# A change to a kernel

A Trainium2 kernel in raw Bass. Each change is traced through the code before it is run; then its result is given, and at the end why.

## The inputs

From the reference program:

~~~python
kernel_name = 'mk_seq_postln_d4_jaxref_r8_5e3ff8'
~~~

The reference program's inputs, by name, type and shape:

~~~text
L0_attn_hidden_states: float32 [1, 1024, 512]
L0_attn_up_w: float32 [128, 512]
L0_attn_gate_w: float32 [128, 512]
L0_attn_local_point: float32 [128]
L0_attn_local_approx_output: float32 [512, 128]
L0_attn_fuse_weight: float32 [512, 128, 6]
L0_attn_discount_factor: float32 [6]
L0_attn_ffn_gate_w: float32 [1248, 512]
L0_attn_ffn_up_w: float32 [1248, 512]
L0_attn_ffn_down_w: float32 [512, 1248]
L0_ffn_W_org: float32 [512, 512]
L0_ffn_lora_down: float32 [8, 512, 64]
L0_ffn_lora_up: float32 [8, 64, 512]
L0_ffn_lora_keys: float32 [8, 128]
L0_ffn_Wq: float32 [128, 512]
L1_attn_weight_qkv: float32 [6144, 512]
L1_attn_weight_proj: float32 [512, 4096]
L1_ffn_gate_w: int32 [512, 1792]
L1_ffn_gate_z: int32 [4, 1792]
L1_ffn_gate_s: float32 [4, 1792]
L1_ffn_up_w: int32 [512, 1792]
L1_ffn_up_z: int32 [4, 1792]
L1_ffn_up_s: float32 [4, 1792]
L1_ffn_down_w: int32 [1792, 512]
L1_ffn_down_z: int32 [14, 512]
L1_ffn_down_s: float32 [14, 512]
L2_attn_Win: float32 [64, 512]
L2_attn_bin: float32 [64]
L2_attn_ln1_w: float32 [4, 64]
L2_attn_ln1_b: float32 [4, 64]
L2_attn_phz_re: float32 [4, 64]
L2_attn_phz_im: float32 [4, 64]
L2_attn_lc_re: float32 [4, 64]
L2_attn_lc_im: float32 [4, 64]
L2_attn_sc_lin: float32 [4, 64]
L2_attn_ln2_w: float32 [4, 64]
L2_attn_ln2_b: float32 [4, 64]
L2_attn_W1: float32 [4, 256, 64]
L2_attn_b1: float32 [4, 256]
L2_attn_W2: float32 [4, 64, 256]
L2_attn_b2: float32 [4, 64]
L2_attn_lnl_w: float32 [64]
L2_attn_lnl_b: float32 [64]
L2_attn_Wout: float32 [512, 64]
L2_attn_bout: float32 [512]
L2_ffn_W_base: float32 [512, 512]
L2_ffn_b_base: float32 [512]
L2_ffn_A: float32 [64, 512]
L2_ffn_B: float32 [512, 64]
L2_ffn_WL: float32 [64, 512]
L2_ffn_WR: float32 [512, 64]
L3_attn_wq_w: float32 [512, 512]
L3_attn_wq_b: float32 [512]
L3_attn_wk_w: float32 [16, 512]
L3_attn_wk_b: float32 [16]
L3_attn_wv_w: float32 [16, 512]
L3_attn_wv_b: float32 [16]
L3_attn_wo_w: float32 [512, 512]
L3_attn_wo_b: float32 [512]
L3_ffn_w_gate: int32 [1376, 512]
L3_ffn_w_up: int32 [1376, 512]
L3_ffn_w_down: int32 [512, 1376]
L3_ffn_scale_gate: float32 []
L3_ffn_scale_up: float32 []
L3_ffn_scale_down: float32 []
~~~

## The kernel

This version passes the check below. Parts that the changes do not touch are left out, as marked.

~~~python
from contextlib import ExitStack
import numpy as np
import concourse.bass as bass
from concourse import mybir
F32 = mybir.dt.float32
F32R = mybir.dt.float32r
BF16 = mybir.dt.bfloat16
I32 = mybir.dt.int32
ALU = mybir.AluOpType
ACT = mybir.ActivationFunctionType
AX = mybir.AxisListType
P = 128
TOK = 1024
DIM = 512
NT = TOK // P
KC = DIM // P
HALF = 512
EPS = 1e-5
FFN_COUNTERS = ("x_hi", "x_lo", "w_hi", "w_lo", "gate_done", "up_done", "gated", "product", "wd_hi", "wd_lo",
                "h_hi", "h_lo", "h_used", "dequantised")
class Chip:
    def __init__(self, nc, ctx):
        self.nc, self.ctx = nc, ctx
        self.x_tok = self.sb("x_tok", [P, NT, DIM], F32)
        self.x_feat = self.sb("x_feat", [P, KC, TOK], F32)
        self.ident = self.sb("ident", [P, P], F32)
        self.stats = self.sb("ln_stats", [P, NT, 6], F32)
        self.mean_var = self.sb("ln_mean_var", [P, NT, 2], F32)
# ... lines 29 to 36 left out
        psum = ctx.enter_context(nc.psum_tensor("psum", [P, 8, 512], F32))
        self.bank = [psum[:, i, :] for i in range(8)]
    def sb(self, name, shape, dt, ctx=None):
        return (ctx or self.ctx).enter_context(self.nc.sbuf_tensor(name, shape, dt))
    def sem(self, name):
        return self.ctx.enter_context(self.nc.semaphore(name))
class Tail:
    NAMES = ("out_ready", "out_taken", "ln_step", "var_ready", "std_ready", "normed", "transposed", "feat_ready")
    def __init__(self, chip, out_bank, tr_bank, last=False):
        self.c, self.out_bank, self.tr_bank, self.last = chip, out_bank, tr_bank, last
        (self.out_ready, self.out_taken, self.ln_step, self.var_ready, self.std_ready, self.normed,
         self.transposed, self.feat_ready) = chip.tail_sems
        self.base = NT * chip.tails
        chip.tails += 1
# ... lines 51 to 53 left out
        def step(ins):
            c.ln_count += 1
            ins.then_inc(self.ln_step, 1)
            dve.wait_ge(self.ln_step, c.ln_count)
# ... lines 58 to 71 left out
    def act_std(self, act, t):
        c, nc = self.c, self.c.nc
        act.wait_ge(self.var_ready, self.base + t + 1)
        nc.scalar.activation(c.std[:, t:t + 1], c.mean_var[:, t, 1:2], ACT.Sqrt,
                             bias=c.eps[:, 0:1]).then_inc(self.std_ready, 1)
    def act_copy(self, act, t):
        c, nc = self.c, self.c.nc
        act.wait_ge(self.transposed, self.base + t + 1)
        src = self.tr_bank[t % 2][:, :].rearrange("p (k n) -> p k n", k=KC)
        nc.scalar.copy(c.x_feat[:, :, t * P:(t + 1) * P], src).then_inc(self.feat_ready, 1)
    def act(self, act):
        for t in range(NT):
            self.act_std(act, t)
            if t and not self.last:
                self.act_copy(act, t - 1)
        if not self.last:
            self.act_copy(act, NT - 1)
            act.wait_ge(self.feat_ready, self.base + NT)
    def pe(self, pe, t):
        c, nc = self.c, self.c.nc
        if self.last:
            return
        pe.wait_ge(self.normed, self.base + t + 1)
        if t + self.base >= 2:
            pe.wait_ge(self.feat_ready, self.base + t - 1)
        for k in range(KC):
            ins = nc.tensor.transpose(self.tr_bank[t % 2][:, k * P:(k + 1) * P],
                                      c.x_tok[:, t, k * P:(k + 1) * P], c.ident[:, :])
        ins.then_inc(self.transposed, 1)
def each_tile(eng, tiles, body):
    body(0, 0, True)
    body(1, 1, True)
    if tiles >= 4:
        with eng.Fori(1, tiles // 2) as i:
            body(2 * i, 0, False)
            body(2 * i + 1, 1, False)
    if tiles % 2:
        body(tiles - 1, 0, False)
def setup(c):
# ... lines 111 to 113 left out
    with nc.Block() as block:
        @block.gpsimd
        def _(pool):
            nc.gpsimd.memset(c.eps[:, :], EPS)
            nc.gpsimd.memset(c.ident[:, :], 0.0).then_inc(zeroed, 1)
            pool.wait_ge(zeroed, 1)
            nc.gpsimd.affine_select(out=c.ident[:, :], in_=c.ident[:, :], compare_op=ALU.not_equal, fill=1.0,
                                    base=0, pattern=[[-1, P]], channel_multiplier=1).then_inc(ready, 1)
            pool.wait_ge(ready, 1)
PASSES = ((0, 0), (0, 1), (1, 0))
class FfnFront:
    UP = 2 * KC * P
    def __init__(self, c, name, weights, zeros=None, scales=None, scale=None, down_too=True):
        self.c, self.scope, self.name = c, ExitStack(), name
        self.weights, self.zeros, self.scales, self.scale = weights, zeros, scales, scale
# ... lines 129 to 140 left out
    def load_tile(self, sp, f, slot):
        sp.dma_start(self.raw[:, slot, :], self.weights[f]).then_inc(self.loaded[slot], 16)
    def load_zeros_scales(self, sp, f):
        sp.dma_start(self.z_int[:, :], self.zeros[f].partition_broadcast(P)).then_inc(self.zs_loaded, 16)
        sp.dma_start(self.s_all[:, :], self.scales[f].partition_broadcast(P)).then_inc(self.zs_loaded, 16)
    def load_first(self, sp):
        self.load_tile(sp, 0, 0)
        if self.zeros is not None:
            self.load_zeros_scales(sp, 0)
        if self.scale is not None:
            for i, one in enumerate(self.scale):
                sp.dma_start(self.sc[:, i:i + 1], one.partition_broadcast(P)).then_inc(self.scale_loaded, 16)
        self.load_tile(sp, 1, 1)
def swiglu(c, front, down=None, last=None, x_loaded=None, first_loads=None, extra_loads=None,
# ... lines 155 to 161 left out
    with ExitStack() as own:
        def sb(n, shape, dt, scope=own):
            return c.sb(f"{name}_{n}", shape, dt, scope)
        def sem(n):
            return c.sem(f"{name}_{n}")
# ... lines 167 to 208 left out
        def split_w_down(engine, g, part):
            for f in groups[g]:
                if part == 0:
                    nc.scalar.copy(wd[:, 0, f, :], w_down[:, f, :]).then_inc(wd_hi, 1)
                else:
                    engine.wait_ge(wd_hi, base["wd_hi"] + f + 1)
                    nc.vector.tensor_tensor(wd[:, 1, f, :], w_down[:, f, :], wd[:, 0, f, :].bitcast(F32),
                                            ALU.subtract).then_inc(wd_lo, 1)
        with nc.Block() as block:
            if table is not None:
                @block.gpsimd
                def _(pool):
                    pool.wait_ge(x_lo, base["x_lo"] + 2)
                    table.pool(pool, lambda pool, f: pool.wait_ge(product, base["product"] + 2 * f + 2))
# ... lines 223 to 227 left out
                def load(f, slot, first):
                    if not first:
                        sp.wait_ge(w_lo, base["w_lo"] + f - 1)
                        front.load_tile(sp, f, slot)
                    if zeros is not None and not (first and slot == 0):
                        sp.wait_ge(zs_used, f)
                        front.load_zeros_scales(sp, f)
                    if first and slot == 1 and extra_loads is not None:
                        extra_loads(sp)
                    if first and slot == 1 and not quantised:
                        sp.dma_start(w_down[:, :, :], down).then_inc(down_loaded, 16)
# ... lines 239 to 303 left out
            def _(act):
                def split_x(half):
                    cols = slice(half * HALF, (half + 1) * HALF)
                    if x_loaded is not None:
                        act.wait_ge(x_loaded[half], 16)
                    nc.scalar.copy(x[:, 0, :, cols], c.x_feat[:, :, cols]).then_inc(x_hi, 1)
                def split_w_up(f, slot, first):
                    if quantised:
                        act.wait_ge(dequantised, base["dequantised"] + f + 1)
                    else:
                        act.wait_ge(loaded[slot], base["loaded"][slot] + 8 * (f - slot) + 16)
                    if not first:
                        act.wait_ge(up_done, base["up_done"] + 2 * f - 2)
                    nc.scalar.copy(w_up[:, slot, 0, :], stage[:, slot, 0:up_width]).then_inc(w_hi, 1)
                def silu(f, fresh=False):
                    for half in range(2):
                        act.wait_ge(gate_done, base["gate_done"] + 2 * f + half + 1)
                        if not (fresh and half == 0):
                            act.wait_ge(product, base["product"] + 2 * f + half)
                        nc.scalar.activation(gate[:, :], g_bank[half][:, :], ACT.Silu).then_inc(gated, 1)
                def tile(f, slot, first):
                    silu(f, first and slot == 0)
                    split_w_up(f + 2, slot, False)
                split_x(0)
                split_w_up(0, 0, True)
                split_x(1)
                split_w_up(1, 1, True)
                if extra_act is not None:
                    extra_act(act)
# ... lines 333 to 356 left out
            def _(dve):
                if scale is not None:
                    dve.wait_ge(scale_loaded, 16 * len(scale))
                def split_x(half):
                    dve.wait_ge(x_hi, base["x_hi"] + half + 1)
                    cols = slice(half * HALF, (half + 1) * HALF)
                    nc.vector.tensor_tensor(x[:, 1, :, cols], c.x_feat[:, :, cols], x[:, 0, :, cols].bitcast(F32),
                                            ALU.subtract).then_inc(x_lo, 1)
# ... lines 365 to 389 left out
                def multiply(f):
                    for half in range(2):
                        dve.wait_ge(gated, base["gated"] + 2 * f + half + 1)
                        dve.wait_ge(up_done, base["up_done"] + 2 * f + half + 1)
                        nc.vector.tensor_tensor(hidden[:, f, half * HALF:(half + 1) * HALF], gate[:, :],
                                                u_bank[half][:, :], ALU.mult).then_inc(product, 1)
                def tile(f, slot, first):
                    multiply(f)
                    split_w_up(f + 2, slot, False)
                split_w_up(0, 0, True)
                split_x(1)
                split_w_up(1, 1, True)
                if extra_dve is not None:
                    extra_dve(dve)
# ... lines 404 to 410 left out
                for t in range(NT):
# ... lines 412 to 414 left out
                    if t + 2 < NT:
                        split_h(dve, t + 2, 0, 1)
    for counter, times in (("x_hi", 2), ("x_lo", 2), ("w_hi", tiles), ("w_lo", tiles), ("gate_done", 2 * tiles),
                           ("up_done", 2 * tiles), ("gated", 2 * tiles), ("product", 2 * tiles),
                           ("wd_hi", tiles), ("wd_lo", tiles), ("h_hi", 2 * NT), ("h_lo", 2 * NT),
                           ("h_used", NT), ("dequantised", tiles if quantised else 0)):
        base[counter] += times
    for slot in range(2):
        base["loaded"][slot] += 16 * len(range(slot, tiles, 2))
def gradient_ffn(c, a):
    nc = c.nc
    G, GRAD_ORDER_MIN, THD = 6, 4, 2.5
    with ExitStack() as own:
        def sb(n, shape):
            return c.sb(f"series_{n}", shape, F32, own)
# ... lines 430 to 441 left out
        def stream(sp):
            sp.dma_start(w_proj[:, :, :, :], a["L0_proj"]).then_inc(proj_loaded, 16)
            for half in range(2):
                cols = slice(half * HALF, (half + 1) * HALF)
                sp.dma_start(c.x_feat[:, :, cols], a["x_feat"].rearrange("(k p) n -> p k n", p=P)[:, :, cols])\
                    .then_inc(x_loaded[half], 16)
        def loads(sp):
            sp.dma_start(point[:, :], a["L0_point"]).then_inc(small_loaded, 16)
            sp.dma_start(disc[:, :], a["L0_disc"].partition_broadcast(P)).then_inc(small_loaded, 16)
            sp.dma_start(w_fuse[:, :, :], a["L0_fuse"]).then_inc(fuse_loaded, 16)
            sp.dma_start(c.x_tok[:, :, :], a["x_tok"].rearrange("(t p) n -> p t n", p=P)).then_inc(tok_loaded, 16)
        def project(pe):
            pe.wait_ge(proj_loaded, 16)
            for half in range(2):
                pe.wait_ge(x_loaded[half], 16)
                for which in range(2):
                    for k in range(KC):
                        ins = nc.tensor.matmul(c.bank[4 + 2 * which + half][:, :], w_proj[:, which, k, :],
                                               c.x_feat[:, k, half * HALF:(half + 1) * HALF],
                                               start=k == 0, stop=k == KC - 1)
            ins.then_inc(projected, 1)
        def series(pe, t, bank):
            if t == 0:
                pe.wait_ge(fuse_loaded, 16)
                pe.wait_ge(step, G + 5)
            for m in range(G + 1):
                nc.tensor.matmul(bank[:, :], terms[:, m, t * P:(t + 1) * P], w_fuse[:, m, :],
                                 start=m == 0, stop=False)
        def ratios(act):
            act.wait_ge(diff_ready, 2)
            nc.scalar.activation(ratio[:, :], diff[:, :], ACT.Exp).then_inc(ratio_ready, 1)
        def make_terms(dve):
            count = 0
            def then(ins):
                nonlocal count
                count += 1
                ins.then_inc(step, 1)
                dve.wait_ge(step, count)
# ... lines 480 to 501 left out
def product_tiles(c, pe, tail, w, t, chunks=KC):
    nc = c.nc
    if t + tail.base >= 2:
        pe.wait_ge(tail.out_taken, tail.base + t - 1)
    for k in range(chunks):
        ins = nc.tensor.matmul(tail.out_bank[t % 2][:, :], c.x_feat[:, k, t * P:(t + 1) * P], w[:, k, :],
                               start=k == 0, stop=k == chunks - 1)
    ins.then_inc(tail.out_ready, 1)
def lora_then_single_key(c, a, load_ahead):
    nc = c.nc
    E, R, K = 8, 64, P
    RC = E * R // P
    KV, PER, SLOTS = 8, 4, 3
    with ExitStack() as own:
        def sb(n, shape):
            return c.sb(f"lora_{n}", shape, F32, own)
        def sem(n):
            return c.sem(f"lora_{n}")
# ... lines 520 to 536 left out
        COEFF_STEP = 6
        with nc.Block() as block:
            @block.sync
            def _(sp):
# ... lines 541 to 543 left out
                sp.dma_start(down[:, :, :], a["L0_lora_down"]).then_inc(w_loaded, 16)
                c.rot.load(sp, a)
                for g in range(KV):
                    if g >= SLOTS:
# ... lines 548 to 555 left out
            def _(pool):
                nc.gpsimd.memset(ones[:, :], 1.0).then_inc(ones_ready, 1)
            @block.tensor
            def _(pe):
# ... lines 560 to 565 left out
                pe.wait_ge(wide_ready, 1)
                nc.tensor.matmul(c.bank[1][:, 0:E], q_wide[:, :], keys[:, :], start=True, stop=True)\
                    .then_inc(scores_ready, 1)
                pe.wait_ge(w_loaded, 32)
# ... lines 570 to 599 left out
            def _(act):
# ... lines 601 to 612 left out
                tail.act(act)
                c.rot.act(act)
                tail_values.act(act)
            @block.vector
            def _(dve):
                count = 0
                def then(ins):
                    nonlocal count
                    count += 1
                    ins.then_inc(step, 1)
                    dve.wait_ge(step, count)
# ... lines 624 to 643 left out
                def add_heads(g):
                    dve.wait_ge(wo_loaded[g % SLOTS], 16 * (g // SLOTS + 1))
                    if g:
                        dve.wait_ge(summed, g)
                    nc.vector.tensor_tensor(pair[:, :, :], wo[:, g % SLOTS, 0:2, :], wo[:, g % SLOTS, 2:4, :],
                                            ALU.add).then_inc(paired, 1)
                    dve.wait_ge(paired, g + 1)
                    nc.vector.tensor_tensor(wo_sum[:, g, :], pair[:, 0, :], pair[:, 1, :], ALU.add)\
                        .then_inc(summed, 1)
# ... lines 653 to 664 left out
                add_heads(7)
                c.rot.dve(dve)
                for i in range(KC):
                    dve.wait_ge(merged, i + 1)
# ... lines 669 to 672 left out
    def __init__(self, c, own):
        self.base, self.bias = c.sb("two_base", [P, KC, DIM], F32, own), c.sb("two_bias", [P, DIM], F32, own)
        self.low, self.high = c.sb("two_low", [64, 2, DIM], F32, own), c.sb("two_high", [64, 2, DIM], F32, own)
        self.loaded, self.base_loaded = c.sem("two_loaded"), c.sem("two_base_loaded")
    def load(self, sp, a):
        sp.dma_start(self.low[:, :, :], a["L2_low"]).then_inc(self.loaded, 16)
        sp.dma_start(self.high[:, :, :], a["L2_high"]).then_inc(self.loaded, 16)
        sp.dma_start(self.base[:, :, :], a["L2_base"]).then_inc(self.base_loaded, 16)
        sp.dma_start(self.bias[:, :], a["L2_bias"].partition_broadcast(P)).then_inc(self.base_loaded, 16)
def two_loras(c, weights):
    nc = c.nc
    R, SCALING = 64, 16 / 64
    with ExitStack() as own:
        def sb(n, shape):
            return c.sb(f"two_{n}", shape, F32, own)
        def sem(n):
            return c.sem(f"two_{n}")
# ... lines 690 to 695 left out
        with nc.Block() as block:
            @block.tensor
            def _(pe):
                pe.wait_ge(summed, 2)
                for i in range(KC):
                    nc.tensor.matmul(c.bank[i][:, :], low_sum[:, i * P:(i + 1) * P], high_sum[:, :],
                                     start=True, stop=True).then_inc(delta_ready, 1)
                pe.wait_ge(eff_ready, KC)
                for t in range(NT):
                    product_tiles(c, pe, tail, w_eff, t)
                    if t:
                        tail.pe(pe, t - 1)
                tail.pe(pe, NT - 1)
            @block.scalar
            def _(act):
                tail.act(act)
            @block.vector
            def _(dve):
                dve.wait_ge(loaded, 32)
                for pair, total in ((low, low_sum), (high, high_sum)):
                    nc.vector.tensor_tensor(total[:, :], pair[:, 0, :], pair[:, 1, :], ALU.add).then_inc(summed, 1)
                dve.wait_ge(base_loaded, 32)
                for i in range(KC):
                    dve.wait_ge(delta_ready, i + 1)
                    nc.vector.scalar_tensor_tensor(w_eff[:, i, :], c.bank[i][:, :], SCALING, base[:, i, :],
                                                   ALU.mult, ALU.add).then_inc(eff_ready, 1)
                for t in range(NT):
                    tail.dve(dve, t, bias)
C_DIM, C_DEPTH, C_FF = 64, 4, 256
class Rotation:
    LEVELS = 10
    def __init__(self, c):
        self.c = c
        self.wave = c.sb("wave", [P, C_DEPTH, TOK], F32)
        self.decay = c.sb("decay", [P, C_DEPTH], F32)
        self.start = c.sb("scan_start", [P, C_DEPTH], F32)
        self.half_ready = c.sem("rot_done")
        self.other, self.tmp = (c.x_feat[:, 2 * i:2 * i + 2, :].rearrange("p a (b n) -> p (a b) n", b=2)
                                for i in range(2))
        self.par = c.sb("rot_par", [P, 4, C_DEPTH], F32)
        self.turn = c.sb("rot_turn", [P, self.LEVELS, 2, C_DEPTH], F32)
        self.small = c.sb("rot_small", [P, 8, C_DEPTH], F32)
        self.sign = c.sb("rot_sign", [P, 1], F32)
        self.loaded, self.step = c.sem("rot_loaded"), c.sem("rot_step")
        self.size_ready, self.root_ready = c.sem("rot_size"), c.sem("rot_root")
        self.decay_ready = c.sem("rot_decay")
        self.turns_ready, self.turn_step = c.sem("rot_turns"), c.sem("rot_turn_step")
    def load(self, sp, a):
        sp.dma_start(self.par[:, :, :], a["L2_par"]).then_inc(self.loaded, 16)
    def act(self, act):
        nc, small = self.c.nc, self.small
        act.wait_ge(self.size_ready, 1)
        nc.scalar.activation(small[:, 5, :], small[:, 4, :], ACT.Sqrt).then_inc(self.root_ready, 1)
        act.wait_ge(self.size_ready, 2)
        nc.scalar.activation(self.decay[:, :], small[:, 6, :], ACT.Tanh).then_inc(self.decay_ready, 1)
    def dve(self, dve):
        nc, small, par = self.c.nc, self.small, self.par
        count = 0
        def then(ins):
            nonlocal count
            count += 1
            ins.then_inc(self.turn_step, 1)
            dve.wait_ge(self.turn_step, count)
        tt, ts, stt = nc.vector.tensor_tensor, nc.vector.tensor_scalar, nc.vector.scalar_tensor_tensor
        big, zero, re, im, size, root, length = (small[:, i, :] for i in range(7))
        dve.wait_ge(self.loaded, 16)
        then(stt(re, par[:, 0, :], -1.0, par[:, 0, :], ALU.mult, ALU.max))
        then(stt(im, par[:, 1, :], -1.0, par[:, 1, :], ALU.mult, ALU.max))
        then(tt(big, re, im, ALU.max))
        then(ts(zero, big, 0.0, None, ALU.is_equal))
        then(tt(length, big, zero, ALU.add))
        then(nc.vector.reciprocal(size, length))
        then(tt(re, par[:, 0, :], size, ALU.mult))
        then(tt(im, par[:, 1, :], size, ALU.mult))
        then(tt(re, re, zero, ALU.add))
        then(tt(size, re, re, ALU.mult))
        then(tt(root, im, im, ALU.mult))
        tt(size, size, root, ALU.add).then_inc(self.size_ready, 1)
        dve.wait_ge(self.root_ready, 1)
        then(tt(length, big, root, ALU.mult))
        nc.vector.tensor_copy(length, length).then_inc(self.size_ready, 1)
        then(nc.vector.reciprocal(size, root))
        then(tt(re, re, size, ALU.mult))
        then(tt(im, im, size, ALU.mult))
        then(tt(size, re, re, ALU.mult))
        then(tt(root, im, im, ALU.mult))
        then(tt(size, size, root, ALU.add))
        then(ts(size, size, -0.5, 1.5, ALU.mult, ALU.add))
        turn = self.turn
        then(tt(turn[:, 0, 0, :], re, size, ALU.mult))
        then(tt(turn[:, 0, 1, :], im, size, ALU.mult))
        for n in range(1, self.LEVELS):
            cos, sin = turn[:, n - 1, 0, :], turn[:, n - 1, 1, :]
            then(tt(re, cos, cos, ALU.mult))
            then(tt(im, sin, sin, ALU.mult))
            then(tt(turn[:, n, 0, :], re, im, ALU.subtract))
            then(stt(turn[:, n, 1, :], cos, 2.0, sin, ALU.mult, ALU.mult))
        nc.vector.tensor_copy(re, re).then_inc(self.turns_ready, 1)
    def pool(self, pool, after_tile):
        nc, wave, other, tmp = self.c.nc, self.wave, self.other, self.tmp
        in_one_tile = {7: 3, 8: 2, 9: 1}
        count = 0
        def then(ins):
            nonlocal count
            count += 1
            ins.then_inc(self.step, 1)
            pool.wait_ge(self.step, count)
        mul = nc.gpsimd.tensor_tensor
        for half, (re, im, sign) in enumerate(((1.0, 0.0, 1.0), (0.0, 1.0, -1.0))):
            rows = slice(half * C_DIM, (half + 1) * C_DIM)
            nc.gpsimd.memset(wave[rows, :, 0:1], re)
            nc.gpsimd.memset(other[rows, :, 0:1], im)
            then(nc.gpsimd.memset(self.sign[rows, :], sign))
        pool.wait_ge(self.turns_ready, 1)
        tile = 0
        for level in range(self.LEVELS):
            n, ops = 1 << level, 0
            def paced(ins):
                nonlocal ops, tile
                then(ins)
                ops += 1
                if level in in_one_tile and ops % in_one_tile[level] == 0:
                    after_tile(pool, tile)
                    tile += 1
            cos, sin = (self.turn[:, level, i, :].unsqueeze(2).to_broadcast([P, C_DEPTH, n]) for i in range(2))
            src, dst = slice(0, n), slice(n, 2 * n)
            paced(mul(tmp[:, :, src], other[:, :, src], sin, ALU.mult))
            paced(mul(wave[:, :, dst], wave[:, :, src], cos, ALU.mult))
            paced(mul(wave[:, :, dst], wave[:, :, dst], tmp[:, :, src], ALU.subtract))
            if level < self.LEVELS - 1:
                paced(mul(tmp[:, :, src], wave[:, :, src], sin, ALU.mult))
                paced(mul(other[:, :, dst], other[:, :, src], cos, ALU.mult))
                paced(mul(other[:, :, dst], other[:, :, dst], tmp[:, :, src], ALU.add))
        pool.wait_ge(self.loaded, 16)
        then(mul(tmp[:, :, 0], self.par[:, 2, :], wave[:, :, 1], ALU.mult))
        then(mul(tmp[:, :, 1], self.par[:, 3, :], other[:, :, 1], ALU.mult))
        then(mul(tmp[:, :, 0], tmp[:, :, 0], tmp[:, :, 1], ALU.subtract))
        nc.gpsimd.tensor_scalar(self.start[:, :], tmp[:, :, 0], self.sign[:, 0:1], None, ALU.mult)\
            .then_inc(self.half_ready, 1)
def conv_stack(c, a, load_ahead):
    nc, rot = c.nc, c.rot
    FT = C_FF // P
    LOW = C_DIM
    ONE = 96
    with ExitStack() as own:
        def sb(n, shape):
            return c.sb(f"conv_{n}", shape, F32, own)
        def sem(n):
            return c.sem(f"conv_{n}")
        packed = sb("packed", [P, KC * LOW + C_DEPTH * FT * LOW + 4 * C_DEPTH + 2])
        w_in = packed[:, 0:KC * LOW].rearrange("p (k d) -> p k d", k=KC)
        at = KC * LOW + C_DEPTH * FT * LOW
        w2 = packed[:, KC * LOW:at].rearrange("p (i f d) -> p i f d", i=C_DEPTH, f=FT)
        cols = packed[:, at:at + 4 * C_DEPTH].rearrange("p (i n) -> p i n", i=C_DEPTH)
        last_cols = packed[0:LOW, at + 4 * C_DEPTH:]
        high = sb("high", [ONE + 1, C_DEPTH * C_FF + DIM])
        w1_all = high[:, 0:C_DEPTH * C_FF].rearrange("p (i f) -> p i f", i=C_DEPTH)
        w_out = high[:, C_DEPTH * C_FF:]
        w1 = sb("w1", [ONE + 1, C_FF])
        col = sb("col", [P, 4])
        rows = sb("rows", [P, 2 * C_DEPTH + 1, LOW])
        fold = sb("fold", [P, LOW])
        fold_sc = sb("fold_sc", [P, C_DEPTH, LOW])
        h, centred, square = sb("h", [P, NT, LOW]), sb("centred", [P, NT, LOW]), sb("square", [P, NT, LOW])
        twice = sb("twice", [P, NT, 2, LOW])
        total, mean, var, rstd = sb("total", [P, NT]), sb("mean", [P, NT]), sb("var", [P, NT]), sb("rstd", [P, NT])
        power = sb("power", [P, NT])
        y, turned, state, back = sb("y", [P, TOK]), sb("turned", [P, TOK]), sb("state", [P, TOK]), sb("back", [P, TOK])
        normed2, hidden = sb("normed2", [ONE + 1, TOK]), sb("hidden", [P, FT, TOK])
        tail = Tail(c, c.bank[4:6], c.bank[6:8])
        tr_bank, half_bank, ff_bank = c.bank[0:2], (c.bank[2], c.bank[7]), c.bank[3:7]
        HT = NT // 2
        in_loaded, loaded, const = sem("in_loaded"), sem("loaded"), sem("const")
        step, h_in = sem("step"), sem("h_in")
        var_ready, rstd_ready = sem("var_ready"), sem("rstd_ready")
        normed, turned_up, y_ready = sem("normed"), sem("transposed"), sem("y_ready")
        back_ready, conv_ready = sem("back_ready"), sem("conv_ready")
        w1_ready, ff_ready, hidden_ready, mlp_ready = sem("w1_ready"), sem("ff_ready"), sem("hidden"), sem("mlp")
        n2_ready, col_ready = sem("n2_ready"), sem("col_ready")
        LOADS = 16 * 3
        with nc.Block() as block:
            @block.sync
            def _(sp):
                sp.dma_start(packed[:, 0:KC * LOW], a["C_packed"][:, 0:KC * LOW]).then_inc(in_loaded, 16)
                sp.dma_start(rows[:, :, :], a["C_rows"].partition_broadcast(P)).then_inc(loaded, 16)
                sp.dma_start(packed[:, KC * LOW:], a["C_packed"][:, KC * LOW:]).then_inc(loaded, 16)
                sp.dma_start(high[:, :], a["C_high"]).then_inc(loaded, 16)
                load_ahead(sp)
            @block.gpsimd
            def _(pool):
                nc.gpsimd.memset(power[:, :], -0.5).then_inc(const, 1)
                pool.wait_ge(const, 1)
                nc.gpsimd.memset(normed2[LOW:ONE + 1, :], 0.0).then_inc(const, 1)
                pool.wait_ge(const, 2)
                nc.gpsimd.memset(fold[:, :], 0.0).then_inc(const, 1)
                pool.wait_ge(const, 3)
                nc.gpsimd.memset(normed2[ONE:ONE + 1, :], 1.0).then_inc(const, 1)
                pool.wait_ge(const, 4)
                nc.gpsimd.affine_select(out=fold[:, :], in_=fold[:, :], compare_op=ALU.not_equal, fill=1.0,
                                        base=0, pattern=[[-1, LOW]], channel_multiplier=1).then_inc(const, 1)
                pool.wait_ge(const, 5)
                nc.gpsimd.affine_select(out=fold[:, :], in_=fold[:, :], compare_op=ALU.not_equal, fill=1.0,
                                        base=-LOW, pattern=[[-1, LOW]], channel_multiplier=1).then_inc(const, 1)
                pool.wait_ge(const, 6)
                pool.wait_ge(loaded, LOADS)
                for i in range(C_DEPTH):
                    ins = nc.gpsimd.tensor_tensor(fold_sc[:, i, :], fold[:, :], rows[:, C_DEPTH + i, :], ALU.mult)
                ins.then_inc(const, 1)
                def root(n):
                    for half in range(2):
                        tiles = slice(half * HT, (half + 1) * HT)
                        pool.wait_ge(var_ready, 2 * n + half + 1)
                        nc.gpsimd.tensor_tensor(rstd[:, tiles], var[:, tiles], power[:, tiles], ALU.pow)\
                            .then_inc(rstd_ready, 1)
                def prepare(i, first):
                    if not first:
                        pool.wait_ge(ff_ready, 4 * i)
                    nc.gpsimd.tensor_copy(w1[:, :], w1_all[:, i, :]).then_inc(w1_ready, 1)
                    if not first:
                        pool.wait_ge(hidden_ready, 4 * i)
                    nc.gpsimd.tensor_copy(col[:, :], cols[:, i, :]).then_inc(col_ready, 1)
                    root(2 * i)
                    root(2 * i + 1)
                prepare(0, True)
                with pool.Fori(1, C_DEPTH) as i:
                    prepare(i, False)
                root(2 * C_DEPTH)
            @block.tensor
            def _(pe):
                pe.wait_ge(in_loaded, 16)
                for t in range(NT):
                    for k in range(KC):
                        ins = nc.tensor.matmul(half_bank[t // HT][:, t % HT * LOW:(t % HT + 1) * LOW],
                                               c.x_feat[:, k, t * P:(t + 1) * P], w_in[:, k, :],
                                               start=k == 0, stop=k == KC - 1)
                ins.then_inc(h_in, 1)
                def transposes(n):
                    for half in range(2):
                        pe.wait_ge(normed, 2 * n + half + 1)
                        for t in range(NT // 2):
                            ins = nc.tensor.transpose(tr_bank[half][:, t * P:(t + 1) * P],
                                                      twice[:, half * NT // 2 + t, :, :]
                                                      .rearrange("p a d -> p (a d)"), c.ident[:, :])
                        ins.then_inc(turned_up, 1)
                def layer(i):
                    transposes(2 * i)
                    for half in range(2):
                        pe.wait_ge(back_ready, 2 * i + half + 1)
                        for t in range(half * NT // 2, (half + 1) * NT // 2):
                            ins = nc.tensor.matmul(half_bank[half][:, t % HT * LOW:(t % HT + 1) * LOW],
                                                   back[:, t * P:(t + 1) * P], fold_sc[:, i, :],
                                                   start=True, stop=True)
                        ins.then_inc(conv_ready, 1)
                    transposes(2 * i + 1)
                    pe.wait_ge(w1_ready, i + 1)
                    for half in range(2):
                        pe.wait_ge(n2_ready, 2 * i + half + 1)
                        for f in range(FT):
                            nc.tensor.matmul(ff_bank[2 * half + f][:, :], w1[:, f * P:(f + 1) * P],
                                             normed2[:, half * HALF:(half + 1) * HALF],
                                             start=True, stop=True).then_inc(ff_ready, 1)
                    for half in range(2):
                        pe.wait_ge(hidden_ready, 4 * i + 2 * half + 2)
                        for t in range(half * NT // 2, (half + 1) * NT // 2):
                            for f in range(FT):
                                ins = nc.tensor.matmul(half_bank[half][:, t % HT * LOW:(t % HT + 1) * LOW],
                                                       hidden[:, f, t * P:(t + 1) * P], w2[:, i, f, :],
                                                       start=f == 0, stop=f == FT - 1)
                        ins.then_inc(mlp_ready, 1)
                pe.wait_ge(const, 7)
                with pe.Fori(0, C_DEPTH) as i:
                    layer(i)
                transposes(2 * C_DEPTH)
                pe.wait_ge(n2_ready, 2 * C_DEPTH + 2)
                for t in range(NT):
                    if t >= 2:
                        pe.wait_ge(tail.out_taken, tail.base + t - 1)
                    nc.tensor.matmul(tail.out_bank[t % 2][:, :], normed2[:, t * P:(t + 1) * P], w_out[:, :],
                                     start=True, stop=True).then_inc(tail.out_ready, 1)
                    if t:
                        tail.pe(pe, t - 1)
                tail.pe(pe, NT - 1)
            @block.scalar
            def _(act):
                act.wait_ge(loaded, LOADS)
                def affine(n, weight, bias):
                    for half in range(2):
                        act.wait_ge(turned_up, 2 * n + half + 1)
                        nc.scalar.activation(normed2[0:LOW, half * HALF:(half + 1) * HALF], tr_bank[half][0:LOW, :],
                                             ACT.Identity, scale=weight, bias=bias).then_inc(n2_ready, 1)
                with act.Fori(0, C_DEPTH) as i:
                    act.wait_ge(col_ready, i + 1)
                    for half in range(2):
                        act.wait_ge(turned_up, 4 * i + half + 1)
                        nc.scalar.activation(y[:, half * HALF:(half + 1) * HALF], tr_bank[half][:, :], ACT.Silu,
                                             scale=col[:, 0:1], bias=col[:, 1:2])\
                            .then_inc(y_ready, 1)
                    affine(2 * i + 1, col[0:LOW, 2:3], col[0:LOW, 3:4])
                    for half in range(2):
                        for f in range(FT):
                            act.wait_ge(ff_ready, 4 * i + 2 * half + f + 1)
                            nc.scalar.activation(hidden[:, f, half * HALF:(half + 1) * HALF],
                                                 ff_bank[2 * half + f][:, :], ACT.Silu)\
                                .then_inc(hidden_ready, 1)
                affine(2 * C_DEPTH, last_cols[:, 0:1], last_cols[:, 1:2])
                tail.act(act)
            @block.vector
            def _(dve):
                state_of = {"count": 0, "base": 0}
                def then(ins):
                    state_of["count"] += 1
                    ins.then_inc(step, 1)
                    dve.wait_ge(step, state_of["base"] + state_of["count"])
                tt, ts = nc.vector.tensor_tensor, nc.vector.tensor_scalar
                def tiles(half):
                    return slice(half * HT, (half + 1) * HT)
                def by_tile(x, half):
                    return x[:, tiles(half)].unsqueeze(2).to_broadcast([P, HT, LOW])
                def flat(half):
                    return h[:, tiles(half), :].rearrange("p t d -> p (t d)")
                def norm(n, copies, update=None):
                    for half in range(2):
                        at = tiles(half)
                        if update is not None:
                            update(half)
                        then(nc.vector.tensor_reduce(total[:, at], h[:, at, :], AX.X, ALU.add))
                        then(ts(mean[:, at], total[:, at], 1.0 / LOW, None, ALU.mult))
                        then(tt(centred[:, at, :], h[:, at, :], by_tile(mean, half), ALU.subtract))
                        then(tt(square[:, at, :], centred[:, at, :], centred[:, at, :], ALU.mult))
                        then(nc.vector.tensor_reduce(total[:, at], square[:, at, :], AX.X, ALU.add))
                        ts(var[:, at], total[:, at], 1.0 / LOW, EPS, ALU.mult, ALU.add).then_inc(var_ready, 1)
                    for half in range(2):
                        at = tiles(half)
                        dve.wait_ge(rstd_ready, 2 * n + half + 1)
                        for j in range(copies):
                            ins = tt(twice[:, at, j, :], centred[:, at, :], by_tile(rstd, half), ALU.mult)
                        ins.then_inc(normed, 1)
                dve.wait_ge(loaded, LOADS)
                dve.wait_ge(rot.half_ready, 1)
                dve.wait_ge(rot.decay_ready, 1)
                dve.wait_ge(h_in, 1)
                for half in range(2):
                    then(tt(h[:, tiles(half), :], half_bank[half][:, 0:HT * LOW].rearrange("p (t d) -> p t d", t=HT),
                            rows[:, 2 * C_DEPTH, :].unsqueeze(1).to_broadcast([P, HT, LOW]), ALU.add))
                norm(0, 2)
                PRE, STEPS = state_of["count"], 30
                with dve.Fori(0, C_DEPTH) as i:
                    state_of["count"], state_of["base"] = PRE, STEPS * i
                    for half in range(2):
                        part = slice(half * HALF, (half + 1) * HALF)
                        dve.wait_ge(y_ready, 2 * i + half + 1)
                        then(tt(turned[:, part], y[:, part], rot.wave[:, i, part], ALU.mult))
                        before = rot.start[:, bass.ds(i, 1)] if half == 0 else state[:, HALF - 1:HALF]
                        then(nc.vector.tensor_tensor_scan(state[:, part],
                                                          rot.decay[:, bass.ds(i, 1)].to_broadcast([P, HALF]),
                                                          turned[:, part], before, ALU.mult, ALU.add))
                        tt(back[:, part], state[:, part], rot.wave[:, i, part], ALU.mult).then_inc(back_ready, 1)
                    def add_conv(half):
                        dve.wait_ge(conv_ready, 2 * i + half + 1)
                        then(tt(flat(half), flat(half), half_bank[half][:, 0:HT * LOW], ALU.add))
                    def add_mlp(half):
                        dve.wait_ge(mlp_ready, 2 * i + half + 1)
                        then(tt(flat(half), flat(half), half_bank[half][:, 0:HT * LOW], ALU.add))
                        then(tt(h[:, tiles(half), :], h[:, tiles(half), :],
                                rows[:, bass.ds(i, 1), :].to_broadcast([P, HT, LOW]), ALU.add))
                    norm(2 * i + 1, 1, add_conv)
                    norm(2 * i + 2, 2, add_mlp)
                    assert state_of["count"] == PRE + STEPS, state_of
                state_of["count"], state_of["base"] = PRE + STEPS * C_DEPTH, 0
                for t in range(NT):
                    tail.dve(dve, t)
HEADS, HD = 32, 16
PROBS = 11
PAIRS = HEADS // 2
SPLIT = 3 * 2 * HD
SHIFTED = SPLIT + 4
def attention_plan():
    order = list(range(NT - 1, -1, -1))
    def max_units(i):
        keys = (order[i] + 1) * P
        found = []
        for lo in range(0, keys, HALF):
            n = min(HALF, keys - lo)
            per = HALF // n
            found += [(range(h, min(h + per, HEADS)), lo, n) for h in range(0, HEADS, per)]
        return [(i, *unit) for unit in found]
    plan, pending, step, value_lag = [], [], 0, 4
    n_max = n_score = 0
    def later(steps, *event):
        pending.append((step + steps, event))
    def flush(everything=False):
        while pending and (everything or min(pending)[0] <= step):
            at = pending.index(min(pending, key=lambda x: x[0]))
            _, event = pending.pop(at)
            plan.append(event)
            if event[0] == "value" and event[4] and event[3] % 4 == 3:
                later(3, "heads", event[1], event[3] // 4)
            elif event[0] == "heads" and event[2] == 1:
                later(2, "turn", event[1])
            elif event[0] == "turn":
                later(2, "project", event[1])
            elif event[0] == "project":
                later(3, "std", event[1])
            elif event[0] == "std":
                later(1, "norm", event[1])
            elif event[0] == "norm":
                later(3, "feat", event[1])
    todo = [unit for i in range(NT) for unit in max_units(i)]
    def next_max():
        nonlocal n_max
        i, *unit = todo.pop(0)
        plan.append(("max", i, n_max, *unit))
        n_max += 1
        if not todo or todo[0][0] != i:
            plan.append(("shift", i))
            later(2, "shift_rows", i)
    early, late = [], []
    for n in range(2 * KC):
        into = early if n < KC else late
        into += [("query", n, k) for k in range(KC)] + [("split", n)]
        if n == 0:
            into += [("turn_values", 0)]
        if n % KC:
            into += [("spread", 4 * (n - 1) + j) for j in range(4)]
        if n % KC == KC - 1:
            into += [("spread", 4 * n + j) for j in range(4)]
    plan += early
    first = len(max_units(0))
    for n in range(first):
        next_max()
        while late and len(late) > 45 * (first - 1 - n) // first:
            plan.append(late.pop(0))
    pending.clear()
    plan.append(("shift_rows", 0))
    ahead = 0
    for i, qt in enumerate(order):
        for n in range(8 * (qt + 1)):
            four, kt, u = n // (4 * (qt + 1)), n // 4 % (qt + 1), n % 4
            u += 4 * four
            plan.append(("score", i, n_score, u, kt))
            if u % 4 == 3:
                for back in (3, 2, 1, 0):
                    later(value_lag, "value", i, n_score - back, u - back, kt == qt, kt)
            n_score += 1
            step += 1
            for _ in range(2 if i == 0 and n % 5 == 4 else 1):
                if todo:
                    next_max()
            flush()
        rest = [p for p in pending if p[1] == ("shift_rows", i + 1)]
        for p in rest:
            pending.remove(p)
            plan.append(p[1])
    step += 1000
    flush(everything=True)
    while pending:
        flush(everything=True)
    return order, plan
class AttentionWeights:
    def __init__(self, c, own):
        def sb(n, shape):
            return c.sb(f"mqa_{n}", shape, F32, own)
        self.wq, self.wo = sb("wq", [P, KC, DIM]), sb("wo", [P, KC, DIM])
        self.wk = sb("wk", [P, KC, P])
        self.bq, self.bk, self.bo = sb("bq", [P, KC]), sb("bk", [P, 1]), sb("bo", [P, DIM])
        self.w_loaded, self.wo_loaded = c.sem("mqa_w_loaded"), c.sem("mqa_wo_loaded")
    def load(self, sp, a):
        for dst, src in ((self.wk, "A_wk"), (self.bk, "A_bk"), (self.wq, "A_wq"), (self.bq, "A_bq")):
            sp.dma_start(dst[:], a[src]).then_inc(self.w_loaded, 16)
        sp.dma_start(self.wo[:, :, :], a["A_wo"]).then_inc(self.wo_loaded, 16)
        sp.dma_start(self.bo[:, :], a["A_bo"].partition_broadcast(P)).then_inc(self.wo_loaded, 16)
def causal_attention(c, weights, load_ahead):
    nc = c.nc
    order, plan = attention_plan()
    EARLY = ("query", "split", "turn_values", "spread")
    TURNS = ("shift_rows", "heads", "turn", "project", "feat")
    turn_use = {e: n for n, e in enumerate(e for e in plan if e[0] in TURNS)}
    SCALE = HD ** -0.5
    HIDE = -3.0e38
    with ExitStack() as own:
        def sb(n, shape, dt=F32, scope=own):
            return c.sb(f"mqa_{n}", shape, dt, scope)
        def sem(n):
            return c.sem(f"mqa_{n}")
# ... lines 1180 to 1189 left out
        both = sb("both", [P, HEADS])
# ... lines 1191 to 1204 left out
        SPREAD_BANKS, QUERY_BANKS = c.bank[2:4], c.bank[4:6]
# ... lines 1206 to 1219 left out
        def cols(t):
            return slice(t * P, (t + 1) * P)
        with nc.Block() as block:
            @block.sync
            def _(sp):
                load_ahead(sp)
                for event in plan:
                    if event[0] == "shift_rows":
                        i = event[1]
                        sp.wait_ge(turn_taken, turn_use[event] + 1)
                        sp.dma_start(stack[SPLIT:SHIFTED, :, cols(order[i])].bitcast(F32), rows[:, i % 2, :].bitcast(F32))\
                            .then_inc(rows_sent[i % 2], 16)
# ... lines 1232 to 1269 left out
            def _(pe):
# ... lines 1271 to 1279 left out
                for event in plan:
# ... lines 1281 to 1294 left out
                    elif kind == "turn_values":
                        for t in range(NT):
                            ins = nc.tensor.transpose(c.bank[6][:, t * 2 * HD:(t + 1) * 2 * HD],
                                                      k_full[SPLIT:P, cols(t)], c.ident[SPLIT:P, SPLIT:P])
                        ins.then_inc(v_turned, 1)
                    elif kind == "spread":
# ... lines 1301 to 1309 left out
                    elif kind == "max":
# ... lines 1311 to 1322 left out
                        if len(heads) == 1:
                            ins = nc.tensor.matmul(out[:, 0:width], stack[0:SPLIT, heads[0] // 2, cols(qt)],
                                                   keys[0:SPLIT, heads[0] % 2, lo:lo + width],
                                                   start=True, stop=not masked)
                        else:
                            for at in range(0, len(heads), 2):
# ... lines 1329 to 1332 left out
                        if masked:
                            diag = out[:, 0:len(heads) * width].rearrange("p (h k) -> p h k", k=width)
                            ins = nc.tensor.matmul(diag[:, :, width - P:width], ident_b[:, :],
                                                   hide_k[:, 0:len(heads), :], start=False, stop=True)
                        ins.then_inc(max_ready, 1)
                    elif kind == "shift_rows":
                        pe.wait_ge(shift_ready, i + 1)
                        nc.tensor.transpose(turn_bank[0:4 * PAIRS, 0:P],
                                            shift[:, i % 2, :, :, :].rearrange("p h s j -> p (h s j)").bitcast(F32),
                                            c.ident[:, :]).then_inc(shift_turned, 1)
                    elif kind == "score":
                        _, _, n, u, kt = event
# ... lines 1345 to 1352 left out
                        ins = nc.tensor.matmul(score_bank[n % 3], keys[0:SHIFTED, head, cols(kt)],
                                               stack[0:SHIFTED, 4 * g:4 * g + 4, cols(qt)],
                                               start=True, stop=True)
                        ins.then_inc(score_ready, 1)
                    elif kind == "value":
# ... lines 1358 to 1367 left out
                    elif kind == "heads":
                        four = 2 * i + event[2]
                        pe.wait_ge(o_copied, four + 1)
                        for j in range(4):
                            ins = nc.tensor.transpose(turn_bank[:, cols(j)], o_sb[:, four % 2, cols(j)], c.ident[:, :])
                        ins.then_inc(heads_turned, 1)
                    elif kind == "turn":
                        pe.wait_ge(turn_taken, turn_use[("heads", i, 1)] + 1)
                        for k in range(KC):
                            ins = nc.tensor.transpose(turn_bank[:, cols(k)], attn[:, i % 2, cols(k)], c.ident[:, :])
                        ins.then_inc(turned, 1)
                    elif kind == "project":
# ... lines 1380 to 1386 left out
                    elif kind == "feat":
                        pe.wait_ge(normed, i + 1)
                        for k in range(KC):
                            ins = nc.tensor.transpose(turn_bank[:, cols(k)], c.x_tok[:, qt, cols(k)], c.ident[:, :])
                        ins.then_inc(feat_turned, 1)
            @block.scalar
# ... lines 1393 to 1448 left out
            def _(dve):
                count = 0
                def then(ins):
                    nonlocal count
                    count += 1
                    ins.then_inc(step, 1)
                    dve.wait_ge(step, count)
                tt, ts, stt = nc.vector.tensor_tensor, nc.vector.tensor_scalar, nc.vector.scalar_tensor_tensor
                columns = c.ident[:, :].rearrange("p (j r) -> p j r", j=4)
                nc.vector.memset(spread[:, :, :, :].bitcast(F32), 0.0).then_inc(spread_built, 1)
                dve.wait_ge(spread_built, 1)
                nc.vector.tensor_copy(spread[:, :, 0, 0:64].rearrange("p j (a r) -> p j a r", a=2),
                                      columns.unsqueeze(2).to_broadcast([P, 4, 2, 32])).then_inc(spread_built, 1)
                nc.vector.tensor_copy(spread[:, :, 1, 64:96], columns).then_inc(spread_built, 1)
                nc.vector.tensor_reduce(head_rows[:, :], c.ident[:, :].rearrange("p (s h r) -> p h s r", h=2, r=HD),
                                        AX.XY, ALU.add).then_inc(head_rows_built, 1)
                dve.wait_ge(head_rows_built, 1)
# ... lines 1466 to 1541 left out
def build(nc, a, out):
    with ExitStack() as ctx:
        c = Chip(nc, ctx)
        setup(c)
        gradient_ffn(c, a)
        c.rot = Rotation(c)
        front1 = FfnFront(c, "L1_ffn", a["L1_w"], zeros=a["L1_z"], scales=a["L1_s"])
        lora_then_single_key(c, a, front1.load_first)
        swiglu(c, front1, table=c.rot)
        front3 = FfnFront(c, "L3_ffn", a["L3_w"], scale=[a["L3_scale_gate"], a["L3_scale_up"], a["L3_scale_down"]])
        with ExitStack() as scope:
# ... lines 1553 to 1555 left out
                def load_both(sp):
                    loras.load(sp, a)
                    attention.load(sp, a)
# ... lines 1559 to 1562 left out
def up_tiles(w, tiles):
    w = np.asarray(w)
    w = np.pad(w, ((0, 0), (0, tiles * P - w.shape[1])))
    return w.reshape(KC, P, tiles, P).transpose(2, 1, 0, 3).reshape(tiles, P, KC * P)
def down_tiles(w, tiles):
    w = np.asarray(w)
    return np.pad(w, ((0, tiles * P - w.shape[0]), (0, 0))).reshape(tiles, P, w.shape[1])
def chunks(w):
    return w.reshape(-1, P, w.shape[1]).transpose(1, 0, 2)
# ... lines 1572 to 1626 left out
def kernel(**inputs):
    import concourse.bacc as bacc
    from concourse.bass_utils import run_bass_kernel_spmd
    nc = bacc.Bacc("TRN2", target_bir_lowering=False, num_devices=1)
    arrays = {f"in_{k}": np.ascontiguousarray(v) for k, v in layout(inputs).items()}
    args = {k[3:]: nc.dram_tensor(k, v.shape, mybir.dt.from_np(v.dtype), kind="ExternalInput").ap()
            for k, v in arrays.items()}
    out = nc.dram_tensor("out_0_dram", (TOK, DIM), F32, kind="ExternalOutput").ap()
    build(nc, args, out)
    r = run_bass_kernel_spmd(nc, [arrays], core_ids=[0])
    return r.results[0]["out_0_dram"].reshape(1, TOK, DIM)
~~~

## The check

Each version is built for the chip and then run in the instruction-level simulator with its race detector on. The run must end, and the outputs must be finite and agree with the reference within bounds. A version can fail by a data race, a semaphore race, a deadlock, NaN or inf, wrong values, a read of memory that it has not written, or a refusal by the build. The simulator fills memory that was never written with NaN and refuses most reads of bytes that still belong to an earlier tile.

## Change 1, to the kernel above

~~~diff
--- before.py
+++ after.py
@@ -929,6 +929,10 @@
                                                c.x_feat[:, k, t * P:(t + 1) * P], w_in[:, k, :],
                                                start=k == 0, stop=k == KC - 1)
                 ins.then_inc(h_in, 1)
+                def keep_busy(times):
+                    for _ in range(times):
+                        nc.tensor.matmul(ff_bank[0][:, 0:256], c.ident[:, :], rot.wave[:, 0, 0:256],
+                                         start=True, stop=True)
                 def transposes(n):
                     for half in range(2):
                         pe.wait_ge(normed, 2 * n + half + 1)
@@ -939,6 +943,7 @@
                         ins.then_inc(turned_up, 1)
                 def layer(i):
                     transposes(2 * i)
+                    keep_busy(4)
                     for half in range(2):
                         pe.wait_ge(back_ready, 2 * i + half + 1)
                         for t in range(half * NT // 2, (half + 1) * NT // 2):
@@ -946,6 +951,7 @@
                                                    back[:, t * P:(t + 1) * P], fold_sc[:, i, :],
                                                    start=True, stop=True)
                         ins.then_inc(conv_ready, 1)
+                    keep_busy(7)
                     transposes(2 * i + 1)
                     pe.wait_ge(w1_ready, i + 1)
                     for half in range(2):
@@ -962,6 +968,7 @@
                                                        hidden[:, f, t * P:(t + 1) * P], w2[:, i, f, :],
                                                        start=f == 0, stop=f == FT - 1)
                         ins.then_inc(mlp_ready, 1)
+                    keep_busy(9)
                 pe.wait_ge(const, 7)
                 with pe.Fori(0, C_DEPTH) as i:
                     layer(i)
~~~

### Trace

1. Hunk by hunk.
   - Hunk 1 defines `keep_busy(times)`: fp32 matmuls with stationary `c.ident` [128,128] and moving `rot.wave[:, 0, 0:256]`, output `ff_bank[0][:, 0:256]`, `start=True, stop=True`, no increment.
   - Hunk 2 adds `keep_busy(4)` after `transposes(2 * i)` and `keep_busy(7)` after the conv matmuls.
   - Hunk 3 adds `keep_busy(9)` after the MLP matmuls. No semaphore or allocation changes.

2. Bank map. `tr_bank` is banks 0 and 1, `half_bank` is banks 2 and 7, and `ff_bank = c.bank[3:7]`, so the new output is bank 3, columns 0 to 255. Contraction is 128 on both sides. The output takes 1024 bytes per partition, inside one 2 KiB bank. Both operands are F32 in SBUF starting at partition 0. The operands are legal for the tensor engine.

3. Who wrote `rot.wave[:, 0, 0:256]`? `Rotation.pool` sets column 0 on rows 0:64 and 64:128. Level 0 fills column 1, level 1 columns 2:4, and so on to level 7, which fills 128:256; level 9 ends at 1024. All 128 partitions are written, and the values are finite table data. Every such write goes through `paced` and `then`, so the pool waits on `step` after each one. This runs in the earlier `swiglu(c, front1, table=c.rot)` block.

4. Could PE read the wave before the pool finished? The pool's queue has waited for each write before its block ends, and in the conv block nothing writes `wave`. Moreover, the first `keep_busy` follows `pe.wait_ge(normed, 1)` and `normed` 2. DVE raises those only after `dve.wait_ge(rot.half_ready, 1)`, which the pool raises on an instruction issued after all wave waits. That chain orders the read by itself. `c.ident` was waited on with `ready` in `setup`.

5. Who reads bank 3 in the loop? Only ACT: `nc.scalar.activation(hidden[:, f, ...], ff_bank[2 * half + f][:, :], ACT.Silu)` with half 0, f 0, which raises `hidden_ready` to 4i+1.

6. Trip i=0. `keep_busy(4)` and `keep_busy(7)` run before any feed-forward matmul of this block, so ACT has no bank 3 read pending here. The real matmul into `ff_bank[0]` follows on PE. Could a dummy land after it and spoil the result? The Trainium skill, in its TensorE page, states that MATMULs start and complete in program order and only LDWEIGHTS is pulled ahead. The real product therefore lands last, and its `start=True` overwrites columns 0:256 instead of adding.

7. `keep_busy(9)` at i=0: PE has passed `hidden_ready` 2 for half 0 and 4 for half 1. Value 1 was the bank 3 read, and those increments come from one in-order ACT queue. No read of bank 3 remains. At i=1, `keep_busy(4)` and `keep_busy(7)` still sit behind that wait, and ACT cannot read bank 3 again until `ff_ready` reaches 5, raised by the real matmul. At i=3, `keep_busy(9)` follows `hidden_ready` 16.

8. Is there a bank collision with other traffic? During `keep_busy(4)` ACT reads banks 0 and 1. During `keep_busy(7)` and `keep_busy(9)` DVE reads banks 2 and 7 in `add_conv` and `add_mlp`. The PSUM page of the Trainium skill makes collision a matter of the same bank and quadrant, and bank 3 is none of these. Clearing written-bits through `start=True` also stays in bank 3, where no accumulation group is open.

9. Can the dummies mask or shift an increment? `ins` in `layer` is assigned separately, and `ins.then_inc(conv_ready, 1)` and `ins.then_inc(mlp_ready, 1)` come before the dummy calls. `keep_busy` binds no outer `ins`. All wait values remain as they were, so there is no new cycle; the extra work only delays PE.

10. Around the loop. Earlier readers of bank 3 belong to the previous stage, whose lines are partly left out (`gate_and_up`, `split_h`). That stage's ACT ends with `act.wait_ge(tail.feat_ready, tail.base + NT)`, behind the last `normed`, and the conv DVE work feeding `normed` comes later still. After the loop the tail uses banks 4 to 7. The last dummy precedes transposes and tail matmuls on PE that carry increments and are waited for, so later users of bank 3 are behind it.

11. Weighing: no access was found unordered, unwritten or illegal, and no dummy result is consumed. The riskiest access is the `keep_busy(9)` write to bank 3 after ACT's Silu read; `pe.wait_ge(hidden_ready, 4 * i + 2 * half + 2)` closes it. The forecast is a pass.

Verdict before the run: it passes the check (chance of passing: 95 in 100).

### Result

The version passed the check. It also gave the right result on a Trainium2 chip.

## Why change 1 passed

A near version failed with a data race:

~~~text
PsumBankConflict: PSUM bank conflict (core 0): PE WRITE(psum) and the earlier DVE READ(psum) both use PSUM bank 2, partitions 0-31, and nothing orders them: the earlier instruction is DVE instruction #471 and engine PE is only synchronized with DVE instructions through #470.
Prior Instruction I-3788 : DVE TensorTensor wait:S[conv_conv_ready]>=R[DVE_tmp_3743] out=[dt.float32@conv_h_set:[[512, 128], [1, 256]]] in=[dt.float32@conv_h_set:[[512, 128], [1, 256]], dt.float32@psum_set+1024:[[4096, 128], [1, 256]]] op=AluOpType.add  update:S[conv_step]++1
[cut]
~~~

From that version to this one:

~~~diff
--- before.py
+++ after.py
@@ -932,5 +932,5 @@
                 def keep_busy(times):
                     for _ in range(times):
-                        nc.tensor.matmul(half_bank[0][:, 256:512], c.ident[:, :], rot.wave[:, 0, 0:256],
+                        nc.tensor.matmul(ff_bank[0][:, 0:256], c.ident[:, :], rot.wave[:, 0, 0:256],
                                          start=True, stop=True)
                 def transposes(n):
~~~

The easiest place to break is a dummy that writes a bank another engine still reads. In this version all dummies write `ff_bank[0]`, bank 3, whose only reader in the loop is the ACT Silu for half 0, f 0. Before `keep_busy(9)`, PE has passed `pe.wait_ge(hidden_ready, 4 * i + 2 * half + 2)`, which covers that read. The next read needs `ff_ready` from the real matmul, which lands after the dummies because matmuls complete in program order, and its `start=True` overwrites.

The near version wrote `half_bank[0][:, 256:512]`, bank 2. `ins.then_inc(conv_ready, 1)` releases DVE to run `add_conv(0)`, which reads `half_bank[0][:, 0:HT * LOW]`, columns 0 to 255. The message names that read: wait on `conv_conv_ready`, input `psum_set+1024`, which is bank 2. `keep_busy(7)` follows on PE with no wait on it. Disjoint columns do not help: the PSUM page of the Trainium skill makes a collision a matter of bank and quadrant, and the message says "both use PSUM bank 2, partitions 0-31". Neither of the two later real writers of that bank shares the fault: the MLP matmuls come behind `normed`, `n2_ready` and `hidden_ready`, and the next conv matmuls behind `back_ready`.

The trace in hindsight. The forecast was right. Steps 5 to 8 decided it: they name bank 3's only reader, the `hidden_ready` wait before `keep_busy(9)` (4 for i=0, 16 for i=3), and that DVE reads banks 2 and 7 meanwhile.

Step 1 miscounts the hunks: the diff has four, and `keep_busy(4)`, `keep_busy(7)` and `keep_busy(9)` are added by hunks 2, 3 and 4. Nothing later rests on that count.

Step 3 is false in "Every such write goes through `paced` and `then`": the column 0 memsets of `wave` carry neither; only the following `self.sign` memset goes through `then`. The result shows no race on PE's read of `wave`.

Step 10 rested partly on left-out lines of the previous stage. The pass settles that doubt for the simulator, and the chip run gave the right result.

To carry over. When filler matmuls are added on PE, check the target's whole PSUM bank, not just its columns, against each read by another engine that an earlier increment has released and PE has not yet waited for.
